# A change to a kernel

A Trainium2 kernel in raw Bass. Each change is traced through the code before it is run; then its result is given, and at the end why.

## The inputs

From the reference program:

~~~python
kernel_name = 'mk_cond_resid_d4_seqx_r4_0da226'
~~~

The reference program's inputs, by name, type and shape:

~~~text
x: float32 [2, 1024, 256]
cond_64: float32 [2, 64]
fside_16xSxS_0: float32 [16, 1024, 1024]
mask_BxS_bf1: bool [2, 1024]
mask_BxS_bk0: bool [2, 1024]
L0_cond_g_norm: float32 [256]
L0_cond_Wq: float32 [256, 1024]
L0_cond_Wkv: float32 [256, 128]
L0_cond_q_scale: float32 [64]
L0_cond_k_scale: float32 [64]
L0_cond_null_attn_bias: float32 [16]
L0_cond_w0: float32 [1, 256]
L0_cond_b0: float32 [256]
L0_cond_g0: float32 [256]
L0_cond_w1: float32 [256, 256]
L0_cond_b1: float32 [256]
L0_cond_g1: float32 [256]
L0_cond_w2: float32 [256, 16]
L0_cond_b2: float32 [16]
L0_cond_Wout: float32 [1024, 256]
L0_cond_g_out: float32 [256]
L1_cond_g_in: float32 [256]
L1_cond_null_attn_bias: float32 [16]
L1_cond_Wq: float32 [256, 1024]
L1_cond_Wkv: float32 [256, 128]
L1_cond_Wo: float32 [1024, 256]
L1_cond_g_out: float32 [256]
L2_cond_wt: float32 [8, 256]
L2_cond_wg: float32 [8, 64]
L2_cond_w_gate: float32 [8, 256, 128]
L2_cond_w_up: float32 [8, 256, 128]
L2_cond_w_down: float32 [8, 128, 256]
L2_cond_sw_gate: float32 [256, 256]
L2_cond_sw_up: float32 [256, 256]
L2_cond_sw_down: float32 [256, 256]
L3_cond_wt: float32 [8, 256]
L3_cond_wg: float32 [8, 64]
L3_cond_w_gate: float32 [8, 256, 128]
L3_cond_w_up: float32 [8, 256, 128]
L3_cond_w_down: float32 [8, 128, 256]
L3_cond_sw_gate: float32 [256, 256]
L3_cond_sw_up: float32 [256, 256]
L3_cond_sw_down: float32 [256, 256]
~~~

## The kernel

This version passes the check below. Parts that the changes do not touch are left out, as marked.

~~~python
import concourse.bass as bass
from concourse import mybir
from contextlib import ExitStack
F32 = mybir.dt.float32
F16 = mybir.dt.float16
I32 = mybir.dt.int32
U8 = mybir.dt.uint8
ALU = mybir.AluOpType
ACT = mybir.ActivationFunctionType
AX = mybir.AxisListType.X
P = 128
B, S, D = 2, 1024, 256
H, DH = 16, 64
INNER = H * DH
TILES = S // P
KC = D // P
HU = 4
HG = H // HU
UNITS = HG * B
STEPS = 2 * TILES
UW = HU * DH
E, M = 8, 128
SM = 256
G = 64
CHUNK = 4
TURNED = 2
CHUNKS = B * TILES // CHUNK
EB = E + SM // M
WS = 256.0
BIG = 60000.0
NEG = -1.0e30
EPS = 1e-5
TAB = S + P
class Plan:
    def __init__(self):
        self.steps = STEPS * UNITS * HU
        self.groups = []
        self.first_group = []
        for n in range(self.steps):
            self.first_group.append(len(self.groups))
            nk = self.tile(n) + 1 - (TURNED if self.turned(n) else 0)
            first = nk if nk <= 2 else (nk + 1) // 2
            self.groups.append((n, 0, first))
            if first < nk:
                self.groups.append((n, first, nk - first))
        self.first_group.append(len(self.groups))
        self.turn_count = [0]
        for n in range(self.steps):
            self.turn_count.append(self.turn_count[-1] + self.turned(n))
    def tile(self, n):
        return (n // (UNITS * HU)) % TILES
    def by_turns(self, n):
        return self.layer(n) == 1 and self.tile(n) >= TILES // 2
    def turned(self, n):
        return 0 <= n < self.steps and n % HU < HU - 1 and self.by_turns(n)
    def turns(self, n):
        return self.turn_count[n + 1]
    def layer(self, n):
        return n // (UNITS * HU * TILES)
    def unit(self, n):
        return n // HU
    def of(self, n):
        return range(self.first_group[n], self.first_group[n + 1])
    def at(self, n):
        return list(self.of(n)) if 0 <= n < self.steps else []
    def groups_done(self, n):
        return self.first_group[n + 1]
def model(nc, a, out):
    plan = Plan()
    N = plan.steps
    ctx = ExitStack()
    with ctx:
        def sb(name, shape, dt=F32):
            return ctx.enter_context(nc.sbuf_tensor(name, shape, dt))
        def pb(name, shape):
            return ctx.enter_context(nc.psum_tensor(name, shape, F32))
        def sem(name):
            return ctx.enter_context(nc.semaphore(name))
        table = nc.dram_tensor("rel_table", (H, TAB), F32).ap()
        x = sb("x", [P, B * TILES, D])
        bias = sb("bias", [P, 2, HU, S])
        moe_w = sb("moe_w", [P, 7680])
        wq = [sb(f"wq{i}", [P, 2, KC, INNER], F16) for i in range(2)]
        wkv = [sb(f"wkv{i}", [P, 2, KC, 2 * DH], F16) for i in range(2)]
        wo = [sb(f"wo{i}", [P, 2, INNER // P, D], F16) for i in range(2)]
        stage = sb("stage", [P, 2, 2048])
        k_a = [sb(f"k_a{i}", [P, B, S], F16) for i in range(2)]
        k_b = [sb(f"k_b{i}", [P, B, S], F16) for i in range(2)]
        v_s = [sb(f"v_s{i}", [P, B * TILES, 2, DH], F16) for i in range(2)]
        q_a = sb("q_a", [P, 2, HU * P], F16)
        q_b = sb("q_b", [P, 2, HU * P], F16)
        q_f = sb("q_f", [P, 2, UW])
        q_n = q_f[:, 0:1, :]
        q_16 = sb("q_16", [P, 2, HU, 2, DH], F16)
        q_sq = q_f[:, 1, :].rearrange("p (h d) -> p h d", h=HU)
        q_ss = sb("q_ss", [P, HU])
        q_r2 = sb("q_r", [P, 2, HU])
        xt = sb("xt", [P, 2, 2, B, KC, P], F16)
        xn = sb("xn", [P, B, D])
        st6 = sb("st6", [P, B, 6])
        mv = sb("mv", [P, B, 2])
        rstd = sb("rstd", [P, B])
        k_d = sb("k_d", [P, B, 2 * DH])
        k_sq = sb("k_sq", [P, B, DH])
        k_ss = sb("k_ss", [P, B])
        k_r = sb("k_r", [P, B])
        biased = sb("biased", [P, 2, S])
        probs = sb("probs", [P, 2, S])
        p_hi = sb("p_hi", [P, 4, 4 * P], F16)
        p_lo = sb("p_lo", [P, 4, 4 * P], F16)
        p_16 = q_f[:, :, :].rearrange("p a n -> p (a n)").bitcast(F16)\
            .rearrange("p (a h n) -> p a h n", a=2, h=2)
        p_t = sb("p_t", [P, 2, 2 * TURNED, P], F16)
        neg_null = sb("neg_null", [P, 4, HU])
        neg_max = sb("neg_max", [P, 2, HU])
        rows = sb("rows", [P, 2, HU])
        d_null = sb("d_null", [P, HU])
        p_null = sb("p_null", [P, HU])
        denom = sb("denom", [P, HU])
        r_den = sb("r_den", [P, HU])
        o_null = sb("o_null", [P, HU, DH])
        o_raw = sb("o_raw", [P, HU, DH])
        o_n = sb("o_n", [P, HU, DH])
        o_16 = sb("o_16", [P, 2, UW], F16)
        ot = sb("ot", [P, 2, UW // P, P], F16)
        ident16 = sb("ident16", [P, P], F16)
        y_acc = sb("y_acc", [P, B, D])
        y_st = sb("y_st", [P, 6])
        y_mv = sb("y_mv", [P, 2])
        y_rs = sb("y_rs", [P, 1])
        y_s = sb("y_s", [P, D])
        ident = sb("ident", [P, P])
        mhalf = sb("mhalf", [P, 16])
        k_scale = sb("k_scale", [P, DH])
        q_scale = sb("q_scale", [P, DH])
        null_b = [sb(f"null_b{i}", [P, H]) for i in range(2)]
        null_k = sb("null_k", [P, DH])
        null_kd = o_raw[:, 3, :]
        w_nk = [sb(f"w_nk{i}", [P, 2, KC, H], F16) for i in range(2)]
        w_nkf = sb("w_nkf", [P, KC, H])
        null_p = moe_w[:, 1536:1536 + INNER]
        null_t = sb("null_t", [P, 2, B, H])
        null_v = sb("null_v", [P, DH])
# ... lines 144 to 148 left out
        mask8 = probs[:, 0, :].bitcast(U8).rearrange("p (l n) -> p l n", l=2)
        ones64 = moe_w[0:G, 6240:6368]
        w1_sb = moe_w[:, 2560:3072].rearrange("p (k n) -> p k n", k=KC)
        w2_sb = moe_w[:, 3072:3104].rearrange("p (k n) -> p k n", k=KC)
        b2_sb = sb("b2_sb", [H, 1])
        rel_i = sb("rel_i", [P, TILES], I32)
# ... lines 155 to 163 left out
        g_rows = o_raw[0:3 * KC, 0:2, :].rearrange("p h d -> p (h d)")
        rh = moe_w[:, 0:512].rearrange("p (k n) -> p k n", k=2)
        re = moe_w[:, 512:1024].rearrange("p (k n) -> p k n", k=2)
        rht = moe_w[:, 1024:1536].rearrange("p (c k n) -> p c k n", c=KC, k=2)
        rvec = moe_w[:, 3104:4128].rearrange("p (v n) -> p v n", v=4)
        junk = moe_w[:, 4128:4384]
        turned_re = re.rearrange("p c n -> p (c n)").rearrange("p (c n) -> p c n", c=KC)
        tab = moe_w[0:H, 4384:4384 + TAB]
        xr = moe_w[:, 7168:7680].bitcast(F16).rearrange("p (a b c n) -> p a b c n", a=2, b=B, c=KC)
        wt_n = moe_w[0:E, 5536:6048].rearrange("p (l n) -> p l n", l=2)
        wg_n = moe_w[0:E, 6048:6176].rearrange("p (l n) -> p l n", l=2)
        cond_n = moe_w[0:B, 6176:6240]
        wt_s = sb("wt_s", [P, 2, 2, KC, E], F16)
        wt_f = sb("wt_f", [P, 2, KC, E])
        wg_t = sb("wg_t", [G, 2, E])
        cond_t = sb("cond_t", [G, B])
        cond_b = moe_w[0:G, 6368:6624].rearrange("p (b n) -> p b n", b=B)
        lg_half = sb("lg_half", [P, 2, B, E])
        place = sb("place", [P, E])
        mx_hi, mx_lo = (t_[:, :, :].rearrange("p a (k n) -> p a k n", k=KC) for t_ in (k_a[0], k_b[0]))
        gates = o_null[:, :, :].rearrange("p h d -> p (h d)").rearrange("p (i t e) -> p i t e", t=CHUNK, e=E)
        gl = [gates[:, i] for i in range(6)]
# ... lines 186 to 190 left out
        h_hi, h_lo = p_hi, p_lo
        moe_h = [moe_w[:, :].bitcast(F16),
                 bias[:, :, :, :].rearrange("p a h n -> p (a h n)")[:, 0:7680].bitcast(F16)]
        def moe_view(layer, hl, off, n):
            base = 2 * off_base[off]
            size = off_size[off]
            return moe_h[layer][:, base + hl * size: base + hl * size + n]
# ... lines 198 to 206 left out
        def halves_first(u):
            return u // UNITS % TILES >= TILES // 2
        def queries_by_dma(u):
            return u >= 0
        def query_turns(u):
            return sum(queries_by_dma(i) for i in range(u + 1))
        def pair_turns(u):
            return sum(queries_by_dma(i) for i in range(u % 2, u + 1, 2))
        def by_dma(u):
            return u // UNITS >= TILES + TILES // 2
        def dma_turns(u):
            return sum(by_dma(i) for i in range(u + 1))
        def pe_turns(u):
            return u + 1 - dma_turns(u)
        def halves_last(u):
            return sum(not halves_first(i) for i in range(u))
        def outputs_read(eng, u):
            if by_dma(u):
                eng.wait_ge(s_turn, 16 * dma_turns(u))
            else:
                eng.wait_ge(s["ot"], pe_turns(u))
        def heads(t, e):
            return t.rearrange("p (c e q) -> p e c q", e=2, q=P)[:, e]
        def null_of(u):
            if u < NU // 2:
                return neg_null[:, u % 4, :]
            T, at_ = divmod(u, UNITS)
            return null_t[:, T % 2, at_ % B, at_ // B * HU:(at_ // B + 1) * HU]
        def free_banks(n):
            return 0 <= n < N - 4 and all(plan.tile(i) < TILES // 2 for i in range(n + 1, n + 4))
        def banks(n):
            if free_banks(n):
                return sc[1][:, 512:1024] if n % HU == 0 else aux, sc[n % 2][:, 512:1024]
            return aux, tp[0] if n < 0 else aux
        def sems(part, names):
            return {name: sem(part + "_" + name) for name in names.split()}
        setup = sems("setup", """mhalf ident ident16 rel place ones penalty big nss nrinv
                    mt gt cb lg lgh half vec var root u tanh h pt t mm mid stats rstd n tanh2 h2
# ... lines 245 to 258 left out
        s_queries = [sem(f"queries_turned{i}") for i in range(2)]
        s_split = sem("probs_split")
        s_probs = [sem(f"probs_turned{i}") for i in range(2)]
        s_pv_turned = sem("pv_turned")
        s_bias = [sem(f"bias_in{i}") for i in range(2)]
        s_stage = [sem(f"stage_in{i}") for i in range(2)]
        s_in = {name: sem("in_" + name) for name in ("x", "x1", "rel", "gain", "w1", "w2", "head", "late", "mask", "moe")}
        def bcast(ap, n):
            return bass.AP(ap.tensor, ap.offset, [[0, P], [1, n]])
        def turned(t):
            dims = [list(d) for d in t.ap]
            step_, n_ = dims[-1]
            dims[-1] = [-step_, n_]
            return bass.AP(t.tensor, t.offset + (n_ - 1) * step_, dims)
        def flat(t):
            names_ = {3: "p a b -> p (a b)", 4: "p a b c -> p (a b c)"}
            return t.rearrange(names_[len(t.shape)]) if len(t.shape) > 2 else t
# ... lines 276 to 285 left out
            def ends(name):
                return moe_view(i, 0, name, sizes[name]), moe_view(i, 1, name, sizes[name])
# ... lines 288 to 298 left out
        PIECE = 256
        pieces = []
        job_end = []
        for jn, (_, ends_, gain, per) in enumerate(jobs):
            for hi, lo, at, size in ends_:
# ... lines 304 to 307 left out
                for c in starts:
                    w = min(step, size - c)
                    pieces.append((jn, hi[:, c:c + w], lo[:, c:c + w], at + c, w, gain,
                                   (at + c) // per if gain is not None else 0))
            job_end.append(len(pieces))
        stage_value = []
        so_far = [0, 0]
# ... lines 315 to 317 left out
        def kv_acts(T):
            return 5 * min(T + 1, TILES) + 3 * max(0, T + 1 - TILES)
        def load_at(jn):
            return 4 * (jn - 3) + 1 + (TILES * HG // 2 if jn >= 6 else 0)
        def y_adds(u):
            T, at_ = divmod(u, UNITS)
            return T * (UNITS - B) + max(0, at_ - B + 1)
        def load_job(eng, jn):
            if jn >= 2:
                eng.wait_ge(job_done, job_end[jn - 2])
            if jn in (3, 6):
                eng.wait_ge(s["wnk"], jn // 3)
            for src, at_, (c, n_) in jobs[jn][0]:
                eng.dma_start(stage[:, jn % 2, at_:at_ + c * n_].rearrange("p (c n) -> p c n", c=c),
                              src).then_inc(s_stage[jn % 2], 16)
        def turn_outputs(eng, u):
            if not by_dma(u):
                return
            eng.wait_ge(s["o_n"], u + 1)
            eng.wait_ge(s["y"], u)
            eng.dma_start_transpose(ot[:, :, :, :].rearrange("p h c q -> p (h c) q"),
                                    o_16[:, :, :].rearrange("p h n -> p (h n)")).then_inc(s_turn, 16)
        def turn_queries(eng, u):
            if not (u < NU and queries_by_dma(u)):
                return
            eng.wait_ge(s["q_low"], query_turns(u))
            if u >= 2:
                eng.wait_ge(s["scores"], HU * (u - 1))
            eng.dma_start_transpose(q_a[:, u % 2, :].rearrange("p (h q) -> p h q", q=P),
                                    q_16[:, u % 2, :, :, :].rearrange("p h e d -> p (h e d)")).then_inc(s_queries[u % 2], 16)
        def turn_probs(eng, n):
            if not plan.turned(n):
                return
            c = plan.turns(n) - 1
            eng.wait_ge(s_split, c + 1)
            if c >= 2:
                eng.wait_ge(s_pv_turned, c - 1)
            eng.dma_start_transpose(p_t[:, c % 2, :, :],
                                    p_16[:, c % 2, :, :].rearrange("p h n -> p (h n)")).then_inc(s_probs[c % 2], 16)
        def write_table(eng, r):
            c0 = (TILES - 2 - 2 * r) * P
            w = 2 * P if r else TAB - c0
            if r == 0:
                eng.wait_ge(setup["pad"], 1)
            eng.wait_ge(setup["tab"], r + 1)
            eng.dma_start(table[:, c0:c0 + w], tab[:, c0:c0 + w]).then_inc(table_in, 16)
        def load_bias(eng, g):
            step, hg = g // HG, g % HG
            layer, t = step // TILES, step % TILES
            w = P * (t + 1)
            if g >= 2:
                eng.wait_ge(s["biased"], UNITS // HG * HU * (g - 1))
            if layer == 0:
                if g % (2 * HG) == 0:
                    eng.wait_ge(table_in, 16 * (g // (2 * HG) + 1))
                src = bass.AP(table.tensor, hg * HU * TAB + (TILES - 1 - t) * P, [[1, P], [TAB, HU], [1, w]])
            else:
                src = a["fside_16xSxS_0"][hg * HU:(hg + 1) * HU, t * P:(t + 1) * P, 0:w]\
                    .rearrange("h p j -> p h j")
            eng.dma_start(bias[:, g % 2, :, 0:w], src).then_inc(s_bias[g % 2], 16)
        HEAD_LOADS = 5
        LATE_LOADS = 3
        NU = N // HU
        U0 = NU // 2
        STEP_N = UNITS * HU
        FIRST, LAST = -20, N + 8
        LINE, ACTIVE, TURN, MIX, SCALE, TURN2, OUT = range(7)
        ROUND = {0: (LINE, 0), 1: (LINE, 1), 6: (ACTIVE, 0), 7: (TURN, 0), 8: (MIX, 0), 11: (MIX, 1),
                 14: (SCALE, 0), 19: (TURN2, 0), 20: (OUT, 0)}
        TANH_AT, ROOT_AT = 2, 12
        IDLE_TURNS = {-7: 4, -5: 8, -4: 2, -3: 2, -2: 2, -1: 2}
        def in_round(n):
            r, at_ = n // STEP_N + 1, n % STEP_N
            return (r, *ROUND[at_]) if 1 <= r <= 3 and at_ in ROUND else (0, None, 0)
        def round_at(n, at_):
            return n // STEP_N + 1 if n % STEP_N == at_ and 0 <= n < 3 * STEP_N else 0
        def first_banks(cn):
            return (sc[0][:, 0:512], sc[0][:, 512:1024]) if cn == 0 else (op[:, :], aux[:, :])
        def logit_bank(cn):
            return sc[1][:, 0:CHUNK * E] if cn == 0 else aux[:, 0:CHUNK * E]
        def gate_step(en, cn):
            return en - (EB * (cn - 1) + (3 if cn == 1 else 1)) if 1 <= cn < 2 * CHUNKS else -1
# ... lines 400 to 476 left out
        def _(pool):
            gp = nc.gpsimd
            chain = [0]
            def link(ins):
                chain[0] += 1
                ins.then_inc(pool_chain, 1)
                pool.wait_ge(pool_chain, chain[0])
# ... lines 484 to 497 left out
            def rel_root():
                pool.wait_ge(setup["var"], 1)
                for c0, c1 in ((TILES - 2, TILES), (0, TILES - 2)):
                    gp.tensor_tensor(rel_rs[:, c0:c1], rel_v[:, c0:c1], mhalf[:, c0:c1], ALU.pow)\
                        .then_inc(setup["root"], 1)
            def row_rstd(r):
                pool.wait_ge(setup["stats"], r + 1)
                link(gp.tensor_scalar(r_rs[:, :], r_mv[:, :, 1], EPS, 0.0, ALU.add, ALU.add))
                gp.tensor_tensor(r_rs[:, :], r_rs[:, :], mhalf[:, 0:2], ALU.pow).then_inc(setup["rstd"], 1)
            def low_half(n):
                jn, hi, lo, at_, w, gain, gc = pieces[n]
                pool.wait_ge(setup["half"], (2, 4 if at_ % INNER < UW else 6, 7 + at_ // 1024)[jn])
                gp.tensor_tensor(lo, stage[:, jn % 2, at_:at_ + w], hi, ALU.subtract).then_inc(job_done, 1)
            def piece(n):
                jn, hi, lo, at_, w, gain, gc = pieces[n]
                pool.wait_ge(s_stage[jn % 2], stage_value[jn])
                src = stage[:, jn % 2, at_:at_ + w]
                if gain is None:
                    link(gp.tensor_scalar(src, src, WS, 1.0, ALU.mult, ALU.mult))
                else:
                    link(gp.tensor_scalar(src, src, g_in[gain][:, gc:gc + 1], WS, ALU.mult, ALU.mult))
                link(gp.tensor_copy(hi, src))
                gp.tensor_tensor(lo, src, hi, ALU.subtract).then_inc(job_done, 1)
            split = [0]
            def split_to(n):
                while split[0] < n:
                    piece(split[0])
                    split[0] += 1
            def lo_of(en):
                pool.wait_ge(f["h_hi"], en + 1)
                gp.tensor_tensor(h_lo[:, en % 4, :], h_f[:, en % 2, :], h_hi[:, en % 4, :], ALU.subtract)\
                    .then_inc(f["h_lo"], 1)
            def query_copy(u):
                if queries_by_dma(u):
                    pool.wait_ge(s_queries[u % 2], 16 * pair_turns(u))
                    gp.tensor_copy(q_b[0:DH, u % 2, :], q_a[0:DH, u % 2, :]).then_inc(s["q_dup"], 1)
                else:
                    pool.wait_ge(s["q_hi"], 2 * (u + 1))
                    gp.tensor_copy(q_a[0:DH, u % 2, :], q_b[0:DH, u % 2, :]).then_inc(s["q_dup"], 1)
                pool.wait_ge(s["q_dup"], u + 1)
            def split_probs(n):
                if not plan.turned(n):
                    return
                c = plan.turns(n) - 1
                w = P * (plan.tile(n) + 1)
                p_f = probs[:, n % 2, w - TURNED * P:w]
                pool.wait_ge(s["probs"], n + 1)
                if c >= 2:
                    pool.wait_ge(s_probs[c % 2], 16 * (c // 2))
                link(gp.tensor_copy(p_16[:, c % 2, 0, :], p_f))
                gp.tensor_tensor(p_16[:, c % 2, 1, :], p_f, p_16[:, c % 2, 0, :], ALU.subtract).then_inc(s_split, 1)
            def low_to(n):
                while split[0] < n:
                    low_half(split[0])
                    split[0] += 1
            pool.wait_ge(setup["mhalf"], 1)
            for n in range(FIRST, LAST):
                m, k = divmod(n, HU)
                if n == -15:
                    rel_root()
                    low_to(job_end[0])
                if n == -13:
                    pool.wait_ge(s_in["head"], 16 * HEAD_LOADS)
                    pool.wait_ge(s_in["mask"], 2 * 16)
                    pool.wait_ge(job_done, split[0])
                    pool.wait_ge(setup["root"], 2)
                    for i in range(2):
                        gp.tensor_scalar(k_b[i][DH:P, :, :].rearrange("p b n -> p (b n)"), mask8[DH:P, i, :],
                                         -1.0, BIG, ALU.add, ALU.mult).then_inc(setup["penalty"], 1)
                    pool.wait_ge(setup["penalty"], 2)
                if n == -12:
                    pool.wait_ge(setup["nss"], 1)
                    link(gp.tensor_tensor(null_r[:, :], null_r[:, :], mhalf[:, 0:1], ALU.pow))
                    gp.tensor_scalar(null_r[:, :], null_r[:, :], 1e12, 1.0, ALU.min, ALU.mult)\
                        .then_inc(setup["nrinv"], 1)
                    low_to(job_end[0] + KC)
                    row_rstd(0)
                if round_at(n, ROOT_AT):
                    row_rstd(round_at(n, ROOT_AT))
                split_probs(n)
                if k == 1 and 1 <= m <= NU:
# ... lines 579 to 585 left out
                    if halves_first(u):
                        link(last)
                        o_f = o_n[:, :, :].rearrange("p h d -> p (h d)")
                        link(gp.tensor_copy(o_16[:, 0, :], o_f))
                        last = gp.tensor_tensor(o_16[:, 1, :], o_f, o_16[:, 0, :], ALU.subtract)
                    last.then_inc(s["o_n"], 1)
                if k == 2 and 0 <= m + 3 < U0:
# ... lines 593 to 609 left out
                if k == 3 and -2 <= m < 0:
                    pool.wait_ge(s["q_nd"], m + 4)
                    pool.wait_ge(job_done, split[0])
                    query_copy(m + 2)
                if k == 3 and 0 <= m < NU:
                    u = m
                    pool.wait_ge(s["probs"], HU * (u + 1))
                    gp.tensor_tensor(d_null[:, :], neg_max[:, u % 2, :], null_of(u), ALU.subtract)\
                        .then_inc(s["d_null"], 1)
                    if m + 2 < NU:
# ... lines 620 to 630 left out
                if k == 3 and 0 <= m + 2 < U0:
# ... lines 632 to 635 left out
                    link(gp.tensor_tensor(null_of(u), null_t[:, T % 2, at_ % B, hs], q_r2[:, u % 2, :], ALU.mult))
                    gp.tensor_tensor(null_of(u), null_of(u), null_b[0][:, hs], ALU.subtract).then_inc(s["null"], 1)
                for T in range(STEPS):
                    n0 = T * STEP_N
# ... lines 640 to 660 left out
                if n == N + 6:
                    lo_of(1)
                for p_ in range(STEPS * B):
                    T, bt = divmod(p_, B)
                    mu = T * UNITS + (HG - 1) * B + bt
                    if n == HU * (mu + 2) + 1:
                        pool.wait_ge(s["y_st"], p_ + 1)
                        link(gp.tensor_scalar(y_rs[:, :], y_mv[:, 1:2], EPS, 0.0, ALU.add, ALU.add))
                        gp.tensor_tensor(y_rs[:, :], y_rs[:, :], mhalf[:, 0:1], ALU.pow).then_inc(s["y_rs"], 1)
                    if n == HU * (mu + 2) + 3:
                        pool.wait_ge(s["y_n"], p_ + 1)
                        if p_ == 0:
                            pool.wait_ge(s_in["late"], 16 * LATE_LOADS)
                        y_t = y_acc[:, bt, :]
                        link(gp.tensor_tensor(y_t, y_t, g_out[T // TILES][:, :], ALU.mult))
                        x_t = x[:, bt * TILES + T % TILES, :]
                        gp.tensor_tensor(x_t, x_t, y_t, ALU.add).then_inc(s["x_new"], 1)
                if n == -9:
                    low_to(job_end[1])
                if n >= -7 and split[0] < job_end[2]:
                    low_to(split[0] + 1)
                if k == 1 and job_end[2] <= split[0] < job_end[9]\
                        and n >= max(2 * STEP_N, 2 * HU * load_at(pieces[split[0]][0])):
                    if split[0] == job_end[2]:
                        pool.wait_ge(setup["vec"], 1)
                    if split[0] == job_end[5]:
                        pool.wait_ge(table_in, 4 * 16)
                        pool.wait_ge(s["wnk"], 2)
                        pool.wait_ge(setup["lgh"], 1)
                    if split[0] == job_end[8]:
                        pool.wait_ge(s["q_proj"], U0)
                    split_to(split[0] + 1)
            split_to(job_end[9])
            pool.wait_ge(s["biased"], N)
            for en in range(2, 2 * CHUNKS * EB):
                if split[0] < len(pieces):
                    split_to(split[0] + 1)
                lo_of(en)
        @block.scalar
        def _(act):
            ac = nc.scalar
            for i, v in enumerate(("w0", "b0", "g0", "b1")):
                act.dma_start(rvec[:, i, :], bcast(a["L0_cond_" + v], D)).then_inc(s_in["rel"], 16)
            for i, v in enumerate(("L0_cond_g_norm", "L0_cond_g1", "L1_cond_g_in")):
                act.dma_start(g_rows[i * KC:(i + 1) * KC, :], a[v].rearrange("(k p) -> k p", p=P))\
                    .then_inc(s_in["gain"], 16)
            act.dma_start(null_k[:, :], bcast(a["cond_64"][0, :], DH)).then_inc(s_in["head"], 16)
            act.dma_start(k_scale[:, :], bcast(a["L0_cond_k_scale"], DH)).then_inc(s_in["head"], 16)
            act.dma_start(q_scale[:, :], bcast(a["L0_cond_q_scale"], DH)).then_inc(s_in["head"], 16)
            act.dma_start(null_b[0][:, :], bcast(a["L0_cond_null_attn_bias"], H)).then_inc(s_in["head"], 16)
            act.dma_start(null_v[:, :], bcast(a["cond_64"][1, :], DH)).then_inc(s_in["head"], 16)
            def table_tanh(r):
                act.wait_ge(setup["root"], 1 if r == 0 else 2)
                act.wait_ge(setup["u"], 2 * r + 2)
                for i in range(2):
                    k_ = TILES - 2 - 2 * r + i
                    ac.activation(re[:, i, :], rh[:, i, :], ACT.Tanh, scale=rel_rs[:, k_:k_ + 1])\
                        .then_inc(setup["tanh"], 1)
            def table_turned(r, bank):
                act.wait_ge(setup["pt"], 2 * r + 1)
                ac.activation(rht.rearrange("p c k n -> p (c k n)"), bank, ACT.Copy).then_inc(setup["t"], 1)
            def table_tanh2(r, bank):
                if r == 0:
                    act.wait_ge(setup["vec"], 2)
                act.wait_ge(setup["pt"], 2 * r + 2)
                for kc in range(KC):
                    ac.activation(turned_re[:, kc, :], bank[:, kc * 2 * P:(kc + 1) * 2 * P], ACT.Tanh,
                                  scale=g1_c[:, kc:kc + 1]).then_inc(setup["tanh2"], 1)
            halves = [0]
            def weight_half(jn, kc, per, c0, c1):
                act.wait_ge(s_stage[jn % 2], stage_value[jn])
                src = stage[:, jn % 2, kc * per + c0:kc * per + c1]
                dst = (wkv if jn == 0 else wq)[0][:, 0, kc, c0:c1]
                ac.activation(src, src, ACT.Copy, scale=g_ws[:, kc:kc + 1]).then_inc(act_chain, 1)
                halves[0] += 1
                act.wait_ge(act_chain, halves[0])
                ac.activation(dst, src, ACT.Copy).then_inc(setup["half"], 1)
            def out_half(c):
                act.wait_ge(s_stage[0], stage_value[2])
                src = stage[:, 0, c * 1024:(c + 1) * 1024]
                ac.activation(src, src, ACT.Copy, scale=WS).then_inc(act_chain, 1)
                halves[0] += 1
                act.wait_ge(act_chain, halves[0])
                ac.activation(flat(wo[0][:, 0])[:, c * 1024:(c + 1) * 1024], src, ACT.Copy).then_inc(setup["half"], 1)
# ... lines 745 to 747 left out
            def x_hi(cn):
                for kc, bank in enumerate(first_banks(cn)):
                    act.wait_ge(f["xt"], KC * cn + kc + 1)
                    if cn >= 2 and kc == 0:
                        act.wait_ge(f["gu"], EB * (cn - 1))
                    ac.activation(mx_hi[:, cn % 2, kc, :], bank, ACT.Copy).then_inc(f["xt_hi"], 1)
            def gate_exp(cn):
                act.wait_ge(f["shifted"], cn + 1)
                ac.activation(gl[1][:, :, :], gl[0][:, :, :], ACT.Exp).then_inc(f["exp"], 1)
            def tenth(en):
                act.wait_ge(f["gu"], en + 1)
                if en >= 1:
                    act.wait_ge(f["leaky"], en)
                ac.activation(g_t, sc[en % 2][:, 0:512], ACT.Copy, scale=0.01 / WS).then_inc(f["tenth"], 1)
            def half(en):
                act.wait_ge(f["h"], en + 1)
                if en >= 4:
                    act.wait_ge(f["down"], 2 * (en - 3))
                ac.activation(h_hi[:, en % 4, :], h_f[:, en % 2, :], ACT.Copy).then_inc(f["h_hi"], 1)
            for n in range(FIRST, LAST):
# ... lines 768 to 784 left out
                if 0 <= i < N:
                    w = P * (plan.tile(i) + 1)
# ... lines 787 to 792 left out
                    if plan.turned(i - 2):
                        act.wait_ge(s_split, plan.turns(i - 2))
                    if i % HU == 0 and u >= 2:
                        act.wait_ge(s["denom"], u - 1)
# ... lines 797 to 846 left out
                def small():
# ... lines 848 to 883 left out
                    if k == 2 and 0 <= m - 1 < NU and not by_dma(m - 1):
                        u = m - 1
                        act.wait_ge(s["ot"], pe_turns(u))
                        if halves_first(u):
                            o_t = second.bitcast(F16)[:, 0:2 * UW].rearrange("p (c q) -> p c q", q=P)
                            ac.activation(ot[:, :, :, :].rearrange("p h c q -> p (h c) q"),
                                          turned(o_t) if u < U0 else o_t, ACT.Copy).then_inc(s["ot_in"], 1)
# ... lines 891 to 938 left out
        def _(dve):
            ve = nc.vector
            chain = [0]
            def link(ins):
                chain[0] += 1
                ins.then_inc(dve_chain, 1)
                dve.wait_ge(dve_chain, chain[0])
            def table_vectors():
# ... lines 947 to 954 left out
                for i in range(2):
                    last = ve.tensor_scalar(rvec[:, i, :], rvec[:, i, :], r_mv[:, i, 0:1], 0.5, ALU.subtract, ALU.mult)
                link(last)
                link(ve.tensor_tensor_reduce(out=junk, in0=rvec[:, 0, :], in1=rvec[:, 1, :], scale=8.0 / D, scalar=0.0,
# ... lines 959 to 965 left out
            def table_line(r, i):
                if r > 0 and i == 0:
                    dve.wait_ge(setup["pt"], 2 * r)
                k_ = TILES - 2 - 2 * r + i
                ve.scalar_tensor_tensor(rh[:, i, :], rvec[:, 0, :], rel_f[:, k_:k_ + 1], rvec[:, 1, :],
                                        ALU.mult, ALU.add).then_inc(setup["u"], 1)
            def table_active(r):
                dve.wait_ge(setup["tanh"], 2 * r + 2)
                ve.scalar_tensor_tensor(rh, re, 1.0, rh, ALU.add, ALU.mult).then_inc(setup["h"], 1)
# ... lines 975 to 987 left out
            def table_scale(r):
                dve.wait_ge(setup["rstd"], r + 1)
                for i in range(2):
                    last = ve.tensor_scalar(rh[:, i, :], rh[:, i, :], r_mv[:, i, 0:1], r_rs[:, i:i + 1],
                                            ALU.subtract, ALU.mult)
                last.then_inc(setup["n"], 1)
            def table_active2(r, bank):
                dve.wait_ge(setup["tanh2"], 2 * r + 2)
                ve.scalar_tensor_tensor(rht.rearrange("p c k n -> p (c k n)"), re.rearrange("p k n -> p (k n)"), 1.0,
                                        bank, ALU.add, ALU.mult).then_inc(setup["h2"], 1)
            def table_gains():
                dve.wait_ge(s_in["w2"], 2 * 16)
                dve.wait_ge(setup["vec"], 1)
                for kc in range(KC):
                    last = ve.tensor_scalar(w2_sb[:, kc, :], w2_sb[:, kc, :], g1_c[:, kc:kc + 1], None, ALU.mult)
                last.then_inc(setup["vec"], 1)
            def row_gains(src):
                dve.wait_ge(setup["gt"], 1)
                ve.tensor_scalar(g_ws[:, :], src[:, 0:KC], WS, None, ALU.mult)
                ve.tensor_scalar(g1_c[:, :], src[:, KC:2 * KC], 0.5, None, ALU.mult)
                ve.tensor_copy(g_in[1][:, :], src[:, 2 * KC:3 * KC]).then_inc(setup["vec"], 1)
            def table_out(r, src):
                dve.wait_ge(setup["mm"], 3 * r + 3)
                c0 = (TILES - 2 - 2 * r) * P
                ve.tensor_scalar(tab[:, c0:c0 + 2 * P], src, b2_sb[:, 0:1], None, ALU.add).then_inc(setup["tab"], 1)
            def x_lo(cn, kc):
                bank = first_banks(cn)[kc]
                dve.wait_ge(f["xt_hi"], KC * cn + kc + 1)
                ve.tensor_tensor(mx_lo[:, cn % 2, kc, :], bank, mx_hi[:, cn % 2, kc, :], ALU.subtract)\
                    .then_inc(f["xt_lo"], 1)
            def over_e(t_):
                return t_[:, :].unsqueeze(2).to_broadcast([P, CHUNK, E])
            def gate_shift(cn):
                layer, ch = divmod(cn, CHUNKS)
                bt = ch * CHUNK // TILES
                if cn == 0:
                    dve.wait_ge(s["o_raw"], NU)
                dve.wait_ge(f["logit"], cn + 1)
                link(ve.scalar_tensor_tensor(gl[2][:, :, :], logit_bank(cn).rearrange("p (t e) -> p t e", t=CHUNK),
                                             0.5 / WS, lg_half[:, layer, bt, :].unsqueeze(1).to_broadcast([P, CHUNK, E]),
                                             ALU.mult, ALU.add))
                link(ve.reduce_max(gm[0][:, :], gl[2][:, :, :], AX))
                ve.tensor_tensor(gl[0][:, :, :], gl[2][:, :, :], over_e(gm[0]), ALU.subtract).then_inc(f["shifted"], 1)
            def gate_scores(cn):
                dve.wait_ge(f["exp"], cn + 1)
                link(ve.reduce_sum(gm[0][:, :], gl[1][:, :, :], AX))
                link(ve.reciprocal(gm[1][:, :], gm[0][:, :]))
                link(ve.tensor_tensor(gl[2][:, :, :], gl[1][:, :, :], over_e(gm[1]), ALU.mult))
            def gate_first(r):
                left = gl[2] if r == 0 else gl[4]
                link(ve.reduce_max(gm[2 + r][:, :], left[:, :, :], AX))
                link(ve.tensor_tensor(gl[3][:, :, :], left[:, :, :], over_e(gm[2 + r]), ALU.is_equal))
                link(ve.tensor_tensor(gl[3][:, :, :], gl[3][:, :, :],
                                      place[:, :].unsqueeze(1).to_broadcast([P, CHUNK, E]), ALU.mult))
            def gate_drop(r):
                left = gl[2] if r == 0 else gl[4]
                link(ve.reduce_max(gm[4][:, :], gl[3][:, :, :], AX))
                link(ve.tensor_tensor(gl[3][:, :, :], gl[3][:, :, :], over_e(gm[4]), ALU.is_equal))
                link(ve.scalar_tensor_tensor(gl[4 + r][:, :, :], gl[3][:, :, :], -4.0, left[:, :, :],
                                             ALU.mult, ALU.add))
            def gate_weights(cn):
                link(ve.scalar_tensor_tensor(gm[4][:, :], gm[2][:, :], 1e-20, gm[3][:, :], ALU.add, ALU.add))
                link(ve.reciprocal(gm[5][:, :], gm[4][:, :]))
                link(ve.tensor_scalar(gl[3][:, :, :], gl[5][:, :, :], 0.0, 1.0 / WS, ALU.is_lt, ALU.mult))
                link(ve.tensor_tensor(gl[3][:, :, :], gl[3][:, :, :], gl[2][:, :, :], ALU.mult))
                ve.tensor_tensor(comb[:, cn % 2, :, :], gl[3][:, :, :], over_e(gm[5]), ALU.mult).then_inc(f["comb"], 1)
# ... lines 1054 to 1067 left out
            def leaky(en):
                dve.wait_ge(f["tenth"], en + 1)
                ve.scalar_tensor_tensor(g_l, sc[en % 2][:, 0:512], 1.0 / WS, g_t, ALU.mult, ALU.max)\
                    .then_inc(f["leaky"], 1)
            def product(en):
                dve.wait_ge(f["leaky"], en + 1)
                if en >= 2:
                    dve.wait_ge(f["h_lo"], en - 1)
                ve.scalar_tensor_tensor(h_f[:, en % 2, :], sc[en % 2][:, 512:1024], 1.0 / WS, g_l,
                                        ALU.mult, ALU.mult).then_inc(f["h"], 1)
            def null_columns(l):
                link(ve.tensor_copy(w_nk[l][:, 0, :, :], w_nkf[:, :, :]))
                ve.tensor_tensor(w_nk[l][:, 1, :, :], w_nkf[:, :, :], w_nk[l][:, 0, :, :], ALU.subtract)\
                    .then_inc(s["wnk"], 1)
            def null_product(kc):
                dve.wait_ge(setup["half"], 5 + kc)
                if kc == 0:
                    dve.wait_ge(setup["nrinv"], 1)
                    link(ve.scalar_tensor_tensor(null_kd[:, :], null_k[:, :], null_r[:, 0:1], k_scale[:, :],
                                                 ALU.mult, ALU.mult))
                src = stage[:, 1, kc * INNER:(kc + 1) * INNER].rearrange("p (h d) -> p h d", h=H)
                prod = null_p.rearrange("p (h d) -> p h d", h=H)
                link(ve.tensor_tensor(prod, src, null_kd[:, :].unsqueeze(1).to_broadcast([P, H, DH]), ALU.mult))
            def null_sum(kc):
                prod = null_p.rearrange("p (h d) -> p h d", h=H)
                link(ve.reduce_sum(w_nkf[:, kc, :], prod, AX))
            def null_norm():
                dve.wait_ge(s_in["head"], 16 * HEAD_LOADS)
                ve.tensor_tensor_reduce(out=null_sq[:, :], in0=null_k[:, :], in1=null_k[:, :], scale=1.0, scalar=0.0,
                                        op0=ALU.mult, op1=ALU.add, accum_out=null_r[:, :]).then_inc(setup["nss"], 1)
                link(ve.scalar_tensor_tensor(k_scale[:, :], k_scale[:, :], 8.0, q_scale[:, :], ALU.mult, ALU.mult))
            def null_step(j):
# ... lines 1100 to 1103 left out
                elif part == 0:
                    if p_ == 0:
                        dve.wait_ge(job_done, job_end[4])
                    src = stage[:, 0, p_ * UW:(p_ + 1) * UW].rearrange("p (h d) -> p h d", h=HU)
                    link(ve.tensor_tensor(prod, src, null_k[:, :].unsqueeze(1).to_broadcast([P, HU, DH]), ALU.mult))
# ... lines 1109 to 1111 left out
            def gate_prep(src):
                dve.wait_ge(setup["mt"], 1)
                link(ve.tensor_scalar(wt_f[:, :, :, :].rearrange("p l k e -> p (l k e)"), src[:, 0:32], WS, None, ALU.mult))
                for l in range(2):
                    link(ve.tensor_copy(wt_s[:, l, 0, :, :], wt_f[:, l, :, :]))
                    ve.tensor_tensor(wt_s[:, l, 1, :, :], wt_f[:, l, :, :], wt_s[:, l, 0, :, :], ALU.subtract)
                ve.tensor_copy(wg_t[:, :, :].rearrange("p l e -> p (l e)"), src[0:G, 32:48])
                link(ve.tensor_copy(cond_t[:, :], src[0:G, 48:50]))
                dve.wait_ge(setup["ones"], 1)
                for b in range(B):
                    last = ve.tensor_scalar(cond_b[:, b, :], ones64[:, :], cond_t[:, b:b + 1], None, ALU.mult)
                last.then_inc(setup["cb"], 1)
            def gate_const(src):
                dve.wait_ge(setup["lg"], 1)
                ve.tensor_scalar(lg_half[:, :, :, :].rearrange("p l b e -> p (l b e)"), src[:, 64:96], 0.5, None, ALU.mult)\
                    .then_inc(setup["lgh"], 1)
            ve.memset(tab[:, S:TAB], NEG).then_inc(setup["pad"], 1)
            gate_prep(op)
            for n in range(FIRST, LAST):
# ... lines 1131 to 1150 left out
                if k == 1 and 1 <= m <= NU:
# ... lines 1152 to 1154 left out
                    if plan.by_turns(HU * u):
                        dve.wait_ge(s_pv_turned, plan.turns(HU * u + 2))
                    ve.tensor_tensor(o_raw[:, :, :], op[:, 0:UW].rearrange("p (h d) -> p h d", h=HU),
                                     o_null[:, :, :], ALU.add).then_inc(s["o_raw"], 1)
# ... lines 1159 to 1161 left out
                if 0 <= i < N:
                    w = P * (plan.tile(i) + 1)
# ... lines 1164 to 1213 left out
                if k == 0 and 0 <= m + 2 < U0:
                    u = m + 2
                    dve.wait_ge(s["q_high"], query_turns(u))
                    ve.tensor_tensor(q_16[:, u % 2, :, 1, :], q_n[:, 0, :].rearrange("p (h d) -> p h d", h=HU),
                                     q_16[:, u % 2, :, 0, :], ALU.subtract).then_inc(s["q_low"], 1)
                if k == 3 and 0 <= m + 2 < NU and not queries_by_dma(m + 2):
                    u = m + 2
                    dve.wait_ge(s["q_hi"], 2 * (u + 1))
                    for e in range(2):
                        ve.tensor_tensor(heads(q_a[DH:P, u % 2, :], e),
                                         first[e * DH:(e + 1) * DH, 0:UW].rearrange("p (c q) -> p c q", q=P),
                                         heads(q_b[0:DH, u % 2, :], e), ALU.subtract).then_inc(s["q_lo"], 1)
                def small():
                    for T in range(STEPS):
# ... lines 1228 to 1247 left out
                        if n == n0 - 7:
                            dve.wait_ge(s["k_hi"], T + 1)
                            cols = slice(t * P, (t + 1) * P)
                            ve.tensor_tensor(k_b[layer][0:DH, :, cols],
                                             second[0:DH, 0:B * P].rearrange("p (b n) -> p b n", b=B),
                                             k_a[layer][0:DH, :, cols], ALU.subtract).then_inc(s["k_lo"], 1)
                            nl_ps = second[:, B * P:B * P + B * H].rearrange("p (b h) -> p b h", b=B)
                            if layer == 0:
# ... lines 1256 to 1259 left out
                            else:
# ... lines 1261 to 1263 left out
                                ve.scalar_tensor_tensor(null_t[:, T % 2, :, :], nl_ps, -DH ** -0.5 / WS,
                                                        null_b[1][:, :].unsqueeze(1).to_broadcast([P, B, H]),
                                                        ALU.mult, ALU.subtract).then_inc(s["null_t"], 1)
                    if k == 2 and 0 <= m - 1 < NU and not halves_first(m - 1):
                        u = m - 1
# ... lines 1269 to 1280 left out
                for j in range(max(1, len(now))):
                    if j < len(now):
# ... lines 1283 to 1285 left out
                        ve.tensor_tensor(p_lo[:, gi % 4, 0:nb * P], tp[gi % 2][:, 0:nb * P],
                                         p_hi[:, gi % 4, 0:nb * P], ALU.subtract).then_inc(s["p_lo"], 1)
                    if j == 0:
                        small()
# ... lines 1290 to 1334 left out
                for p_ in range(STEPS * B):
# ... lines 1336 to 1341 left out
                    if n == HU * (mu + 2) + 2:
                        dve.wait_ge(s["y_rs"], p_ + 1)
                        ve.tensor_scalar(y_acc[:, bt, :], y_acc[:, bt, :], y_mv[:, 0:1], y_rs[:, 0:1],
                                         ALU.subtract, ALU.mult).then_inc(s["y_n"], 1)
            for en in range(2, 2 * CHUNKS * EB + 2):
                if en < 2 * CHUNKS * EB:
# ... lines 1348 to 1371 left out
        def _(pe):
            te = nc.tensor
            def three(out_, l_hi, l_lo, r_hi, r_lo, first, last):
                te.matmul(out_, l_hi, r_hi, start=first, stop=False)
                te.matmul(out_, l_hi, r_lo, start=False, stop=False)
                return te.matmul(out_, l_lo, r_hi, start=False, stop=last)
            def table_turn(r, half_, bank):
                pe.wait_ge(setup["n" if half_ else "h"], r + 1)
                for kc in range(KC):
                    for i_ in range(2):
                        at_ = (kc * 2 + i_) * P
                        last = te.transpose(bank[:, at_:at_ + P], rh[:, i_, kc * P:(kc + 1) * P], ident[:, :])
                last.then_inc(setup["pt"], 1)
            def table_mix(r, i_, o_):
                pe.wait_ge(setup["t"], r + 1)
                if r == 0:
                    pe.wait_ge(s_in["w1"], 16)
                for kc in range(KC):
                    last = te.matmul(o_, rht[:, kc, i_, :], w1_sb[:, kc, :], start=(kc == 0), stop=(kc == KC - 1))
                last.then_inc(setup["mm"], 1)
            def table_out(r, o_):
                pe.wait_ge(setup["h2"], r + 1)
                if r == 0:
                    pe.wait_ge(setup["vec"], 2)
                for kc in range(KC):
                    last = te.matmul(o_, w2_sb[:, kc, :], rht[:, kc, :, :].rearrange("p k n -> p (k n)"),
                                     start=(kc == 0), stop=(kc == KC - 1))
                last.then_inc(setup["mm"], 1)
            def gate_turn(bank):
                pe.wait_ge(s_in["moe"], 5 * 16)
                for l in range(2):
                    for kc in range(KC):
                        at_ = (l * KC + kc) * E
                        te.transpose(bank[:, at_:at_ + E], wt_n[:, l, kc * P:(kc + 1) * P], ident[0:E, 0:E])
                    te.transpose(bank[0:G, 32 + l * E:32 + (l + 1) * E], wg_n[:, l, :], ident[0:E, 0:E])
                te.transpose(bank[0:G, 48:50], cond_n, ident[0:B, 0:B]).then_inc(setup["mt"], 1)
            def gains_turn(bank):
                pe.wait_ge(s_in["gain"], 3 * 16)
                te.transpose(bank[:, 0:3 * KC], g_rows[:, :], ident[0:3 * KC, 0:3 * KC]).then_inc(setup["gt"], 1)
            def gate_lin(bank):
                pe.wait_ge(setup["cb"], 1)
                for l in range(2):
                    for b in range(B):
                        at_ = 64 + (l * B + b) * E
                        last = te.matmul(bank[:, at_:at_ + E], cond_b[:, b, :], wg_t[:, l, :], start=True, stop=True)
                last.then_inc(setup["lg"], 1)
            pe.wait_ge(setup["ident"], 1)
            free = {0: [], 1: [], 2: [], 3: []}
            def release(b_):
                for sem_, value in free[b_]:
                    pe.wait_ge(sem_, value)
            def take(second_, *after):
                b_ = 2
                if free_banks(slot_n) and (second_ or slot_n % HU == 0):
                    b_ = slot_n % 2 if second_ else 1
                if slot_n < 0 and second_:
                    b_ = 3
                release(b_)
                free[b_] = after
            def pv(gi):
# ... lines 1432 to 1434 left out
                nk = plan.tile(n) + 1
# ... lines 1436 to 1452 left out
            def pv_turned(n):
# ... lines 1454 to 1457 left out
                nk = plan.tile(n) + 1
                c = plan.turns(n) - 1
                pe.wait_ge(s_probs[c % 2], 16 * (c // 2 + 1))
                for jj in range(TURNED):
                    j = nk - TURNED + jj
# ... lines 1463 to 1487 left out
            def logits(cn):
                layer = cn // CHUNKS
                pe.wait_ge(f["xt_lo"], KC * (cn + 1))
                if cn == 0:
                    pe.wait_ge(s["biased"], N)
                for i_ in range(CHUNK):
                    cols = slice(i_ * P, (i_ + 1) * P)
                    for kc in range(KC):
                        last = three(logit_bank(cn)[:, i_ * E:(i_ + 1) * E], mx_hi[:, cn % 2, kc, cols], mx_lo[:, cn % 2, kc, cols],
                                     wt_s[:, layer, 0, kc, :], wt_s[:, layer, 1, kc, :], kc == 0, kc == KC - 1)
                last.then_inc(f["logit"], 1)
            def gate_up(en):
# ... lines 1500 to 1505 left out
                if cn % CHUNKS == 0:
                    pe.wait_ge(job_done, job_end[9 + 4 * layer] if e >= E else job_end[7 + 4 * layer])
                for name, at_ in (("gate", 0), ("up", 512)):
                    for kc in range(KC):
# ... lines 1510 to 1518 left out
            def down(en):
# ... lines 1520 to 1522 left out
                if cn % CHUNKS == 0:
                    pe.wait_ge(job_done, job_end[9 + 4 * layer] if e >= E else job_end[8 + 4 * layer])
                name, c0 = ("down", e * D) if e < E else ("sdown", (e - E) * D)
                size = 2048 if e < E else 512
# ... lines 1527 to 1535 left out
            def idle_turns(count, bank):
                for _ in range(count):
                    te.transpose(bank[:, 0:P], ident[:, :], ident[:, :])
# ... lines 1539 to 1541 left out
            for n in range(FIRST, LAST):
# ... lines 1543 to 1554 left out
                if 0 <= i < N:
                    layer, t, u = plan.layer(i), plan.tile(i), plan.unit(i)
# ... lines 1557 to 1581 left out
                if k == 0 and 0 <= m - 2 < NU:
# ... lines 1583 to 1589 left out
                    if u % U0 == 0:
                        pe.wait_ge(job_done, job_end[3 * layer + 2])
                    for cc in range(UW // P):
                        rows_ = hg * (UW // P) + cc
# ... lines 1594 to 1606 left out
                if k == 1 and 0 <= m + 3 < NU:
# ... lines 1608 to 1614 left out
                    if hg == 0:
# ... lines 1616 to 1618 left out
                        if T == TILES:
                            pe.wait_ge(job_done, job_end[4])
                    if T == 0 and bt == 0:
                        pe.wait_ge(job_done, job_end[0] + KC * (hg + 1))
                    for kc in range(KC):
                        cols = slice(hg * UW, (hg + 1) * UW)
# ... lines 1625 to 1629 left out
                def small():
                    for T in range(STEPS):
# ... lines 1632 to 1641 left out
                        if n == n0 - 11:
                            take(True, (s["kv_v"], T + 1))
                            pe.wait_ge(s["xt_lo"], T + 1)
                            if t == 0:
                                pe.wait_ge(job_done, job_end[3 * layer])
                            for bt in range(B):
                                for kc in range(KC):
# ... lines 1649 to 1741 left out
def kernel(**inputs):
# ... lines 1743 to 1747 left out
    for name, value in inputs.items():
# ... lines 1749 to 1752 left out
        aps[name] = nc.dram_tensor("in_" + name, v.shape, mybir.dt.from_np(v.dtype), kind="ExternalInput").ap()
    out = nc.dram_tensor("out", (B, S, D), F32, kind="ExternalOutput").ap()
# ... lines 1755 to 1757 left out
~~~

## The check

Each version is built for the chip and then run in the instruction-level simulator with its race detector on. The run must end, and the outputs must be finite and agree with the reference within bounds. A version can fail by a data race, a semaphore race, a deadlock, NaN or inf, wrong values, a read of memory that it has not written, or a refusal by the build. The simulator fills memory that was never written with NaN and refuses most reads of bytes that still belong to an earlier tile.

## Change 1, to the kernel above

~~~diff
--- before.py
+++ after.py
@@ -50,7 +50,7 @@
     def tile(self, n):
         return (n // (UNITS * HU)) % TILES
     def by_turns(self, n):
-        return self.layer(n) == 1 and self.tile(n) >= TILES // 2
+        return self.tile(n) >= TILES // 2
     def turned(self, n):
         return 0 <= n < self.steps and n % HU < HU - 1 and self.by_turns(n)
     def turns(self, n):
@@ -108,8 +108,8 @@
         probs = sb("probs", [P, 2, S])
         p_hi = sb("p_hi", [P, 4, 4 * P], F16)
         p_lo = sb("p_lo", [P, 4, 4 * P], F16)
-        p_16 = q_f[:, :, :].rearrange("p a n -> p (a n)").bitcast(F16)\
-            .rearrange("p (a h n) -> p a h n", a=2, h=2)
+        p_16 = [t_.bitcast(F16).rearrange("p (a h n) -> p a h n", a=2, h=2)
+                for t_ in (moe_w[:, 2048:2560], q_f[:, :, :].rearrange("p a n -> p (a n)"))]
         p_t = sb("p_t", [P, 2, 2 * TURNED, P], F16)
         neg_null = sb("neg_null", [P, 4, HU])
         neg_max = sb("neg_max", [P, 2, HU])
@@ -353,7 +353,7 @@
             if c >= 2:
                 eng.wait_ge(s_pv_turned, c - 1)
             eng.dma_start_transpose(p_t[:, c % 2, :, :],
-                                    p_16[:, c % 2, :, :].rearrange("p h n -> p (h n)")).then_inc(s_probs[c % 2], 16)
+                                    p_16[plan.layer(n)][:, c % 2, :, :].rearrange("p h n -> p (h n)")).then_inc(s_probs[c % 2], 16)
         def write_table(eng, r):
             c0 = (TILES - 2 - 2 * r) * P
             w = 2 * P if r else TAB - c0
@@ -544,8 +544,8 @@
                 pool.wait_ge(s["probs"], n + 1)
                 if c >= 2:
                     pool.wait_ge(s_probs[c % 2], 16 * (c // 2))
-                link(gp.tensor_copy(p_16[:, c % 2, 0, :], p_f))
-                gp.tensor_tensor(p_16[:, c % 2, 1, :], p_f, p_16[:, c % 2, 0, :], ALU.subtract).then_inc(s_split, 1)
+                link(gp.tensor_copy(p_16[plan.layer(n)][:, c % 2, 0, :], p_f))
+                gp.tensor_tensor(p_16[plan.layer(n)][:, c % 2, 1, :], p_f, p_16[plan.layer(n)][:, c % 2, 0, :], ALU.subtract).then_inc(s_split, 1)
             def low_to(n):
                 while split[0] < n:
                     low_half(split[0])
@@ -687,6 +687,9 @@
                         pool.wait_ge(table_in, 4 * 16)
                         pool.wait_ge(s["wnk"], 2)
                         pool.wait_ge(setup["lgh"], 1)
+                    if split[0] == job_end[6]:
+                        for i in range(2):
+                            pool.wait_ge(s_probs[i], 16 * (plan.turns(N // 2 - 1) // 2))
                     if split[0] == job_end[8]:
                         pool.wait_ge(s["q_proj"], U0)
                     split_to(split[0] + 1)
~~~

### Trace

**Step 1. The diff, hunk by hunk.**
- `by_turns` loses `self.layer(n) == 1`. This affects `groups`, `turn_count`, `turned`, `turns`, and the waits on `s_split`, `s_probs` and `s_pv_turned`.
- `p_16` becomes a list of two views: `moe_w[:, 2048:2560]` for layer 0 and `q_f` for layer 1.
- `turn_probs` takes its DMA source by `plan.layer(n)`.
- `split_probs` takes its hi and lo destinations by `plan.layer(n)`.
- The Pool piece loop gains two waits on `s_probs` at `split[0] == job_end[6]`.

**Step 2. Counts in `Plan`.** UNITS = 8, HU = 4, TILES = 8 and N = 16·8·4 = 512. Layer 0 covers n 0..255, and tile 4 of layer 0 starts at n = 128. Turned steps in layer 0 are 4 tiles · 8 units · 3 heads = 96, the first at n = 128 and the last at n = 254. Layer 1 adds c = 96..191, from n = 384. For tile 4, `nk` = 5 − 2 = 3, giving groups of 2 and 1. For tile 7, `nk` = 6, giving 3 and 3. Each fits the four blocks of a `p_hi` slot, and no group is empty. `first_group` and `at` follow the same list, so the group-indexed waits shift with it.

**Step 3. Shape of the new view.** `moe_w[:, 2048:2560]` is 512 fp32, or 1024 fp16, and 2·2·256 = 1024. `q_f` flattens to the same 512 fp32. One slot `[P, 2, 256]` flattens to 512 columns, and `p_t[:, c % 2]` is `[P, 4, 128]`, so the transpose shapes agree. The DMA transpose needs 2-byte elements, an SBUF destination, a multiple of 16 partitions and the hardware descriptor path. The first three hold. The issuing engine is in left-out lines and is not changed. Pool reads and writes SBUF only. No allocation grows.

**Step 4. Slot reuse in `p_16`.** Before writing slot c % 2, Pool does `pool.wait_ge(s_probs[c % 2], 16 * (c // 2))`. For c = 2 that is 16, the full count of turn 0's DMA. For c = 95 it is 16·47, which covers turns 1, 3, ..., 93. For c = 96 it is 16·48, every even turn of layer 0. The Trainium skill's DMA page says that only the full 16 means the data has landed, and these are whole multiples. Two turns on one semaphore do not overlap, because Pool waits for turn c − 2 before raising `s_split` for turn c. The copy to hi is linked before the subtract reads it. This reuse is ordered.

**Step 5. Who else uses fp32 columns 2048:2560 of `moe_w`?** `rh`, `re` and `rht` end at 1536, `w1_sb` starts at 2560, `rvec` at 3104, and `tab` at 4384. `null_p` is 1536:2560 and does overlap. Could `null_product` still be in flight at n = 128? Its write and the read in `null_sum` are both wrapped in `link`, so DVE waits for each. That work belongs to the setup weights. The visible Pool entry at n = 128 is `pool.wait_ge(s["probs"], n + 1)`, behind attention that depends on later DVE work. The layer 1 use in `null_step` has a product only HU·DH = 256 wide. Its definition of `prod` is left out, so its columns cannot be placed. The other left-out alias lines cannot be placed either.

**Step 6. Do the MoE weights reach those columns during layer 0?** `load_at(6)` = 12 + 1 + 16 = 29, so job 6 may start at n ≥ 232, while layer 0 tile 7 is still turning. `moe_w` holds 7680 fp32. The gate weights take KC·E·M = 2048 elements, and hi plus lo fill 2048 fp32, as do up and down. The three shared pieces of 512 complete 7680. `gate_up` waits `job_end[7]` and `down` waits `job_end[8]`, so job 6 reads as gate and job 7 as up. `off_base` is left out. With offsets in that order, gate fills 0:2048 and up fills 2048:4096, so job 6 misses the new buffer and job 7 hits it.

**Step 7. The new wait.** `plan.turns(N // 2 - 1)` = turns(255) = 96, so each parity waits for 16·48 = 768. Even turns number 48 and odd turns number 48, so the values are exactly reached by layer 0. They cover the last DMA reads from `moe_w` before `split_to` writes the first piece of job 7. `load_at(7)` = 33 puts that piece at n ≥ 264, so Pool has already issued `split_probs(254)`. Pool's own copies precede those DMAs through `s_split`. The increments for turns 96 and later need Pool at n = 384, after this point, so they cannot satisfy the wait early.

**Step 8. Can that wait hang?** Turn 95 needs `s_split` = 96 and `s_pv_turned` ≥ 94. Both concern n ≤ 254, and Pool has finished its step for that. With 2048/256 = 8 pieces, one per four steps, job 6 runs at about n = 233..261, and job 7 starts at 265. Job 8's load waits for `job_end[6]`, already counted. Printed lines show no need for Pool work after 265 to finish turn 95.

**Step 9. Does the earlier Pool wait close a loop inside layer 0?** `split_probs(n)` now blocks on probs(n) for k = 0..2. Pool already waits at k = 3 for `HU * (u + 1)`, which is the same lead. The query work for unit m + 2 is copied at Pool k = 3 of m, seven or more steps before its scores are due in the loop. ACT's buffer wait is `act.wait_ge(s_split, plan.turns(i - 2))`, two steps behind. DVE makes `q_low` for m + 2 at k = 0. Each printed consumer lies behind its producer. The issuing loop of the transposes and `small` are partly left out.

**Step 10. Consumers of `p_t`.** `pv_turned` waits `16 * (c // 2 + 1)`: 16 for c = 0, 768 for c = 95. The DMA waits `s_pv_turned` ≥ c − 1 before it reuses a `p_t` slot. DVE waits `plan.turns(HU * u + 2)` before reading `op`: at u = 32 that is turns(130) = 3. At u = 31, `by_turns(124)` is false and no wait is emitted. The operand that `pv_turned` takes for `v_s` is left out.

**Step 11. Does reversed row order in layer 0 matter?** The bias source steps +1 per partition, and `turned(o_t) if u < U0` reverses rows after the output transpose. A DMA transpose of `probs` keeps column q as partition q, so the partial sums from both paths share one row order. Hi plus lo keeps the same split precision as before.

**Step 12. Layer 1's buffer.** `q_f` is now first written by a turn at c = 96, n = 384, as it was before with c = 0. The waits on `s_probs` only add order there.

**Step 13. Weighing.** No fault is found in the printed lines. The riskiest new access is Pool's write of job 7 over `moe_w[:, 2048:2560]` after the layer 0 transposes. It is closed by `pool.wait_ge(s_probs[i], 16 * (plan.turns(N // 2 - 1) // 2))`. What remains is an alias in left-out lines, most likely the product in `null_step`, which would be a race. The forecast is a pass.

Verdict before the run: it passes the check (chance of passing: 77 in 100).

### Result

The version passed the check.

## Why change 1 passed

A near version deadlocked:

~~~text
DeadlockException: Deadlock detected!
simulate(): machine quiescent with 7 timeline(s) still parked — deadlock:
  Core 0: SP waits for PL, PL waits for SP.
  Core 0: SP is stuck at I-576 (EventSemaphore, just before kernel.py:355): probs_split (Sem213) is 80 and must be >= 81. PL I-3949 (TensorTensor, kernel.py:548) would add 1, but comes 7 instructions after I-3938, where PL is stuck; 111 more instructions would add to it.
[cut]
~~~

From that version to this one:

~~~diff
--- before.py
+++ after.py
@@ -110,5 +110,5 @@
         p_lo = sb("p_lo", [P, 4, 4 * P], F16)
         p_16 = [t_.bitcast(F16).rearrange("p (a h n) -> p a h n", a=2, h=2)
-                for t_ in (moe_w[:, 0:512], q_f[:, :, :].rearrange("p a n -> p (a n)"))]
+                for t_ in (moe_w[:, 2048:2560], q_f[:, :, :].rearrange("p a n -> p (a n)"))]
         p_t = sb("p_t", [P, 2, 2 * TURNED, P], F16)
         neg_null = sb("neg_null", [P, 4, HU])
@@ -686,8 +686,9 @@
                     if split[0] == job_end[5]:
                         pool.wait_ge(table_in, 4 * 16)
+                        pool.wait_ge(s["wnk"], 2)
+                        pool.wait_ge(setup["lgh"], 1)
+                    if split[0] == job_end[6]:
                         for i in range(2):
                             pool.wait_ge(s_probs[i], 16 * (plan.turns(N // 2 - 1) // 2))
-                        pool.wait_ge(s["wnk"], 2)
-                        pool.wait_ge(setup["lgh"], 1)
                     if split[0] == job_end[8]:
                         pool.wait_ge(s["q_proj"], U0)
~~~

The risk is Pool's reuse of `moe_w[:, 2048:2560]`: expert weights land there after the layer 0 transposes have read it. `pool.wait_ge(s_probs[i], 16 * (plan.turns(N // 2 - 1) // 2))` asks for 16·48 = 768 on each parity, which is all 96 layer 0 turns. Pool makes the splits that those turns need, in program order, so the wait is safe only after `split_probs(254)`.

At `job_end[6]` the next piece is job 7. `load_at(7)` = 33, so n ≥ 264, first at 265 with `k == 1`.

The near version put the wait at `job_end[5]`, before job 6: `load_at(6)` = 29, first at n = 233. By then Pool has issued 26·3 + 2 = 80 splits. The message agrees: `probs_split` is 80, SP needs 81, and PL, stuck earlier in its stream, would add it. The early position went with the buffer `moe_w[:, 0:512]`. With gate in 0:2048 and up in 2048:4096 (likely, since `off_base` is left out), job 6 overwrites that one and job 7 the new one, so moving the buffer allows the later wait.

The rule, that an in-order engine must not wait for work that needs its own later increments, comes from the code and the message.

On a chip. No chip run of this version is shown, and a pass in the simulator leaves that open.

The trace in hindsight. The forecast was right. Steps 7 and 8 decided it: 768 per parity, met only by turns whose splits Pool has issued before n = 265.

Step 9 is false in "seven or more steps before its scores are due": Pool's n = 4m + 3 and unit m + 2 starts at index 4m + 8, so five; the lead of i over n is left out.

Step 6 rests on a guess at `off_base`. Steps 5, 9 and 10 leave doubts in left-out lines: `prod` in `null_step`, the issuing loop and `small`, and the operand in `pv_turned`. The pass settles them for the simulator's checks. The near version's other position of the wait shows that the loop tested in step 8 was a real risk.

To carry over. When a wait protecting a reused buffer sits on the engine that feeds the awaited transfers, count how many of them that engine has fed at the wait's loop index. If the wait needs more, move the buffer to bytes overwritten later so the wait can come later.
